# A change to a kernel

A Trainium2 kernel in raw Bass. Each change is traced through the code before it is run; then its result is given, and at the end why.

## The inputs

From the reference program:

~~~python
kernel_name = 'mk_sandwich_d1_jaxref_r4_b998a3'
~~~

The reference program's inputs, by name, type and shape:

~~~text
L0_attn_x: float32 [2, 2048, 256]
L0_attn_in_proj_W: float32 [2048, 256]
L0_attn_in_proj_b: float32 [2048]
L0_attn_conv_w: float32 [512, 4]
L0_attn_conv_b: float32 [512]
L0_attn_dyn_W: float32 [96, 512]
L0_attn_dyn_b: float32 [96]
L0_attn_dt_c: float32 [32]
L0_attn_selB_W: float32 [64, 512]
L0_attn_selC_W: float32 [64, 512]
L0_attn_seldt_W: float32 [32, 512]
L0_attn_beta_W: float32 [32, 512]
L0_attn_beta_b: float32 [32]
L0_attn_rg_W: float32 [32, 512]
L0_attn_rg_b: float32 [32]
L0_attn_ug_W: float32 [32, 512]
L0_attn_ug_b: float32 [32]
L0_attn_Q_W: float32 [1024, 512]
L0_attn_out_W: float32 [256, 512]
L0_attn_D: float32 [512]
L0_attn_rms_w: float32 [256]
L0_attn_gn_w: float32 [512]
L0_attn_gn_b: float32 [512]
L0_ffn_Wr: float32 [256, 8]
L0_ffn_W1: float32 [8, 256, 1024]
L0_ffn_b1: float32 [8, 1024]
L0_ffn_W2: float32 [8, 1024, 256]
L0_ffn_b2: float32 [8, 256]
~~~

## The kernel

This version passes the check below. Parts that the changes do not touch are left out, as marked.

~~~python
from contextlib import ExitStack
import concourse.bass as bass
from concourse import mybir
F32 = mybir.dt.float32
U32 = mybir.dt.uint32
ALU = mybir.AluOpType
ACT = mybir.ActivationFunctionType
AX = mybir.AxisListType
P = 128
B, S, DM, DI, H, HD = 2, 2048, 256, 512, 32, 16
L = S // P
KM, KI = DM // P, DI // P
NCH = S // 512
NSM = 11
E, FF = 8, 1024
FT = FF // P
NV = KI * NCH
NF = NCH * 2 * FT
KR1, KR2, WR = 3, 5, 4
UNITS = [14 + 9 * i // 4 for i in range(L + 1)]
C_CW, C_CB, C_BV, C_BZ, C_D, C_GW, C_GB, C_RMS = 0, 16, 20, 24, 28, 32, 36, 40
NCOL = 42
def build(nc, x, wv, wz, wk, wq, wsm, wo, cols, bk_row, bsm_row, dtc_row, rope, ident_d, group_d,
          wr, w1, b1, w2, b2, out):
    with ExitStack() as ctx:
        def sb(name, shape, dt=F32):
            return ctx.enter_context(nc.sbuf_tensor(name, shape, dt))
        def sem(name):
            return ctx.enter_context(nc.semaphore(name))
        kz = sb("kz", [P, 17408])
        uT = sb("uT", [P, KI * S])
        xnT = sb("xnT", [P, KM, S])
        wshare = sb("wshare", [P, 4608])
        wz_s = sb("wz_s", [P, KM, DI])
        wo_s = sb("wo_s", [P, KI, DM])
        coef = sb("coef", [P, 11 * 512])
        work = sb("work", [P, 7680])
        col = sb("col", [P, NCOL])
        bk_s = sb("bk_s", [1, 2 * DI])
        bsm_s = sb("bsm_s", [P, NSM * H])
        dtc_s = sb("dtc_s", [P, H])
        ident = sb("ident", [P, P])
        group = sb("group", [P, P])
        onerow = sb("onerow", [1, P])
        endf = sb("endf", [P, 12 * H])
        small = sb("small", [P, 576])
        wr_s = sb("wr_s", [P, KM, E])
        idx = sb("idx", [1, 8], U32)
        b2_s = sb("b2_s", [P, 2, DM])
        kap_d = nc.dram_tensor("kap_d", (L, P, 2 * DI), F32).ap()
        x1_d = nc.dram_tensor("x1_d", (P, L, DM), F32).ap()
        ps = ctx.enter_context(nc.psum_tensor("ps", [P, 8, 512], F32))
        def k_ring(slot):
            return kz[:, slot * 1024:(slot + 1) * 1024].rearrange("p (i n) -> p i n", i=2)
        def k1(i):
            return k_ring(i % KR1)
        def k2_slot(j):
            return (0, 2, 1, 3, 4)[j % KR2]
        def k2(j):
            return k_ring(k2_slot(j))
        y_tok = kz[:, 5120:13312].rearrange("p (j n) -> p j n", j=L)
        hid = kz[:, 3072:5120]
        x2T = kz[:, 5120:9216].rearrange("p (k t) -> p k t", k=KM)
        x1_back = kz[:, 5120:9216].rearrange("p (j d) -> p j d", j=L)
        w1_r = [kz[:, 9216 + 1024 * r:9728 + 1024 * r].rearrange("p (k n) -> p k n", k=KM) for r in range(WR)]
        w2_r = [kz[:, 9728 + 1024 * r:10240 + 1024 * r].rearrange("p (f n) -> p f n", f=2) for r in range(WR)]
        r_tok = kz[:, 13312:17408].rearrange("p (j d) -> p j d", j=L)
        VB = 19 * P
        vbuf = [work[:, i * VB:(i + 1) * VB].rearrange("p (j c) -> p j c", c=P) for i in range(2)]
        sall = coef[:].rearrange("p (q j h) -> p q j h", q=NSM, j=L)
        sall_j = coef[:].rearrange("p (q j h) -> p j q h", q=NSM, j=L)
        uT3 = uT[:].rearrange("p (g t) -> p g t", g=KI)
        x_in = uT[:, 0:L * DM].rearrange("p (j d) -> p j d", j=L)
        x_c = uT[:, L * DM:2 * L * DM].rearrange("p (j d) -> p j d", j=L)
        x_re = coef[:, 0:L * DM].rearrange("p (j d) -> p j d", j=L)
        x1_tok = x_re
        wv_s = wshare[:, 0:KM * DI].rearrange("p (k n) -> p k n", k=KM)
        wsm_s = wshare[:, KM * DI:KM * DI + KI * NSM * H].rearrange("p (k n) -> p k n", k=KI)
        wk_s = wshare[:, 2560:4608].rearrange("p (k i n) -> p k i n", k=KM, i=2)
        wq_s = wshare[:, 0:4096].rearrange("p (k i n) -> p k i n", k=KI, i=2)
        cf = coef[:].rearrange("p (q j h) -> p q j h", q=11, j=L)
        G_, H_, RHO, CV, CVS = 0, 4, 8, 9, 10
        PSt = work[:, 0:3072].rearrange("p (a c n) -> p a c n", a=2, c=3)
        tmp = work[:, 3072:7680]
        mt = work[:, 0:3072].rearrange("p (c o g i) -> p c o g i", o=2, g=KI, i=3)
        st6 = small[:, 0:96].rearrange("p (j s) -> p j s", s=6)
        mv = small[:, 96:128].rearrange("p (j s) -> p j s", s=2)
        mean1, rs1 = small[:, 128:144], small[:, 144:160]
        t0, t1, t2 = small[:, 160:176], small[:, 176:192], small[:, 192:208]
        gst6 = small[:, 208:304].rearrange("p (g n s) -> p g n s", g=KI, n=NCH)
        gmv = small[:, 304:312].rearrange("p (g s) -> p g s", s=2)
        gq = small[:, 312:320].rearrange("p (g s) -> p g s", s=2)
        gA, gB, gt = small[:, 320:324], small[:, 324:328], small[:, 328:332]
        gsb = small[:, 332:340].rearrange("p (g s) -> p g s", s=2)
        pool_j = small[:, 340:372].rearrange("p (k j) -> p k j", k=KM)
        pooled = small[:, 372:374]
        lg, mx8, wrow, wbc = small[0:1, 376:384], small[0:1, 384:392], small[0:1, 392:396], small[:, 396:398]
        eps5, eps6 = small[:, 398:399], small[:, 399:400]
        b1_s = small[:, 400:416].rearrange("p (e f) -> p e f", e=2)
        spc = small[:, 416:448]
        sp_t = small[:, 448:480]
        rs2, m2 = small[:, 480:496], small[:, 496:512]
        one_c = small[:, 512:513]
        dd, nb = small[:, 544:560], small[:, 560:576]
        nb1 = mean1
        x_loaded = sem("x_loaded")
        xr_loaded = sem("xr_loaded")
        wa_loaded = sem("wa_loaded")
        wq_loaded = sem("wq_loaded")
        wk_loaded = sem("wk_loaded")
        eb_loaded = sem("eb_loaded")
        w_loaded = [sem(f"w_loaded{r}") for r in range(WR)]
        k_stored = [sem(f"k_stored{r}") for r in range(KR1)]
        k_loaded = [sem(f"k_loaded{r}") for r in range(KR2)]
        x1_ready = sem("x1_ready")
        gn_ready = sem("gn_ready")
        yn_ready = sem("yn_ready")
        xl_ready = sem("xl_ready")
        ln_ready = sem("ln_ready")
        rn_ready = sem("rn_ready")
        fin_ln = sem("fin_ln")
        fn_ready = sem("fn_ready")
        x1_stored = sem("x1_stored")
        x1_loaded = sem("x1_loaded")
        k_ready = sem("k_ready")
        out_stored = sem("out_stored")
        xc_ready = sem("xc_ready")
        xt_ready = sem("xt_ready")
        xt_done = sem("xt_done")
        v_ready = sem("v_ready")
        v_done = sem("v_done")
        conv_done = sem("conv_done")
        u_ready = sem("u_ready")
        sm_ready = sem("sm_ready")
        sm_done = sem("sm_done")
        hd_vec = sem("hd_vec")
        hd_act = sem("hd_act")
        st_vec = sem("st_vec")
        st_act = sem("st_act")
# ... lines 140 to 146 left out
        mt_ready = sem("mt_ready")
        scan_done = sem("scan_done")
        start_ready = sem("start_ready")
        start_used = sem("start_used")
# ... lines 151 to 178 left out
        vec_chain = sem("vec_chain")
        act_chain = sem("act_chain")
        def szb(i):
            return work[:, (i % 2) * 512:(i % 2 + 1) * 512]
        def y2(n):
            return work[:, 2048 + (n % 2) * 2048:2048 + (n % 2 + 1) * 2048].rearrange("p (g t) -> p g t", g=KI)
        def hbuf(i):
            return hid[:, (i % 4) * 512:(i % 4 + 1) * 512]
        def k_stored_count(b, i):
            return 16 * (b * len(range(i % KR1, L - 3, KR1)) + i // KR1 + 1)
        def k_loaded_count(b, j):
            per = len([q for q in range(3, L) if q % KR2 == j % KR2])
            return 16 * (b * per + len([q for q in range(3, j + 1) if q % KR2 == j % KR2]))
        def HS(n):
            return work[:, n * 512:(n + 1) * 512].rearrange("p (j h) -> p j h", j=L)
        block = ctx.enter_context(nc.Block())
        @block.sync
        def _(sp):
            def load(dst, src):
                sp.dma_start(dst, src).then_inc(consts_loaded, 16)
            def load_x(b):
                if b > 0:
                    sp.wait_ge(y2_ready, b * NV)
                sp.dma_start(x_in, x[b].rearrange("(c j) d -> c j d", j=L)).then_inc(x_loaded, 16)
            def load_wa(b):
                if b > 0:
                    sp.wait_ge(kq_ready, b * 2 * L)
                sp.dma_start(wv_s, wv.rearrange("(k p) n -> p k n", p=P)).then_inc(wa_loaded, 16)
                sp.dma_start(wsm_s, wsm.rearrange("(k p) n -> p k n", p=P)).then_inc(wa_loaded, 16)
                sp.dma_start(wk_s, wk.rearrange("(k p) i n -> p k i n", p=P)).then_inc(wk_loaded, 16)
            def load_rope(b):
                if b > 0:
                    sp.wait_ge(kq_used, b * 2 * L)
                sp.dma_start(HS(14), rope[:]).then_inc(rope_loaded, 16)
            def choose_experts(b):
                sp.wait_ge(idx_ready, b + 1)
                chosen = []
                for e in range(2):
                    ex = sp.value_load(idx[0:1, e:e + 1], min_val=0, max_val=E - 1)
                    chosen.append(ex)
                    sp.dma_start(b1_s[:, e], b1[bass.ds(ex, 1)].rearrange("e p f -> p (e f)")
                                 ).then_inc(eb_loaded, 16)
                    sp.dma_start(b2_s[:, e], b2[bass.ds(ex, 1)].to_broadcast([P, DM])).then_inc(eb_loaded, 16)
                return chosen
            def load_pairs(b, chosen, first, last):
                for p in range(first, last):
                    if p >= WR:
                        sp.wait_ge(d_done, b * NF + 2 * (p - WR) + 2)
                    f = 2 * (p % FT)
                    ex, f = chosen[f // FT], f % FT
                    sp.dma_start(w1_r[p % WR], w1[bass.ds(ex, 1)].rearrange("e (k p) n -> p (e k) n", p=P)
                                 [:, :, f * P:(f + 2) * P]).then_inc(w_loaded[p % WR], 16)
                    sp.dma_start(w2_r[p % WR], w2[bass.ds(ex, 1)].rearrange("e (f p) n -> p (e f) n", p=P)
                                 [:, f:f + 2, :]).then_inc(w_loaded[p % WR], 16)
            def pairs_for(units):
                return min(max((units - 1) // 2 + WR, WR), NF // 2)
            load_x(0)
            load(ident[:], ident_d[:])
            load(col[:], cols[:])
            load_wa(0)
            load(bk_s[:], bk_row[:])
            load(bsm_s[:], bsm_row.to_broadcast([P, NSM * H]))
            load(dtc_s[:], dtc_row.to_broadcast([P, H]))
            load(wz_s[:], wz.rearrange("(k p) n -> p k n", p=P))
            load(wo_s[:], wo.rearrange("(k p) n -> p k n", p=P))
# ... lines 244 to 288 left out
        def _(pe):
            mm, tr = nc.tensor.matmul, nc.tensor.transpose
            def normed_x(b):
                for j in range(L):
                    pe.wait_ge(xc_ready, b * L + j + 1)
                    if j >= 2:
                        pe.wait_ge(xt_done, b * L + j - 1)
                    for k in range(KM):
                        t = tr(ps[:, 4 + j % 2, k * P:(k + 1) * P], x_c[:, j, k * P:(k + 1) * P], ident[:])
                    t.then_inc(xt_ready, 1)
            def values(b):
                pe.wait_ge(wa_loaded, b * 32 + 32)
                pe.wait_ge(xt_done, b * L + L)
                for i in range(KI * NCH):
                    g, n = i // NCH, i % NCH
                    if i >= 4:
                        pe.wait_ge(v_done, b * NV + i - 3)
                    for k in range(KM):
                        t = mm(ps[:, i % 4, :], wv_s[:, k, g * P:(g + 1) * P], xnT[:, k, n * 512:(n + 1) * 512],
                               start=(k == 0), stop=(k == KM - 1))
                    t.then_inc(v_ready, 1)
            def head_projections(b):
                pe.wait_ge(u_ready, b * KI + KI)
                for j in range(L):
                    if j >= 2:
                        pe.wait_ge(sm_done, b * L + j - 1)
                    for k in range(KI):
                        t = mm(ps[:, 6 + j % 2, 0:NSM * H], uT3[:, k, j * P:(j + 1) * P], wsm_s[:, k, :],
                               start=(k == 0), stop=(k == KI - 1))
                    t.then_inc(sm_ready, 1)
            def token_u(b, i, j):
                if i >= 2:
                    pe.wait_ge(ut_used, 2 * L * b + i - 1)
                if i == L:
                    pe.wait_ge(mt_ready, b * 2 + 2)
                for g in range(KI):
                    t = tr(ps[:, (2 if i < L else 4) + i % 2, g * P:(g + 1) * P], uT3[:, g, j * P:(j + 1) * P], ident[:])
                t.then_inc(ut_ready, 1)
            def keys(b):
                pe.wait_ge(v_done, b * NV + KI * NCH)
                pe.wait_ge(wk_loaded, b * 16 + 16)
                for i in range(L):
                    j = L - 1 - i
                    token_u(b, i, j)
                    if i >= 1:
                        pe.wait_ge(kq_used, 2 * L * b + i)
                    for c in range(2):
                        o = ps[:, c, :]
                        for k in range(KM):
                            mm(o, xnT[:, k, j * P:(j + 1) * P], wk_s[:, k, c, :], start=(k == 0), stop=False)
                        t = mm(o, onerow[:], bk_s[:, c * DI:(c + 1) * DI], start=False, stop=True)
                    t.then_inc(kq_ready, 1)
                    if b > 0:
                        experts(b - 1, UNITS[i], UNITS[i + 1])
            def turn_ends(b):
                pe.wait_ge(kq_used, 2 * L * b + L)
                pe.wait_ge(ut_used, 2 * L * b + L)
                for o in range(2):
                    pe.wait_ge(end_ready, b * 2 + o + 1)
                    if o:
                        pe.wait_ge(mt_ready, b * 2 + 1)
                    for c in range(3):
                        for g in range(KI):
                            t = tr(ps[:, (3 * o + c) % 4, g * P:(g + 1) * P],
                                   tmp[:, 1536 * o + c * 512 + g * P:1536 * o + c * 512 + (g + 1) * P], ident[:])
                    t.then_inc(end_turned, 1)
            def turn_starts(b):
                pe.wait_ge(scan_done, b + 1)
                hist = tmp[:, 3072:4608].rearrange("p (c g i) -> p i g c", g=KI, i=3)
                for o in range(2):
                    for g in range(KI):
                        t = tr(ps[:, 6 + o, g * P:(g + 1) * P], hist[:, o, g, 0:P], ident[:])
                t.then_inc(start_ready, 1)
            def turn_y(b, j):
                pe.wait_ge(kq_used, 2 * L * b + L + j + 1)
                if j >= 2:
                    pe.wait_ge(yt_done, b * L + j - 1)
                else:
                    pe.wait_ge(start_used, b + 1)
                for g in range(KI):
                    for i in range(2):
                        t = mm(ps[:, 6 + j % 2, g * P:(g + 1) * P], k2(j)[:, i, g * P:(g + 1) * P], ident[:],
                               start=(i == 0), stop=(i == 1))
                t.then_inc(yt_ready, 1)
            def queries(b):
                pe.wait_ge(wq_loaded, b * 16 + 16)
                pe.wait_ge(mt_ready, b * 2 + 2)
                token_u(b, L, 0)
                for j in range(L):
                    if j + 1 < L:
                        token_u(b, L + j + 1, j + 1)
                    if j >= 2:
                        pe.wait_ge(kq_used, 2 * L * b + L + j - 1)
                    for c in range(2):
                        for k in range(KI):
                            t = mm(ps[:, 2 * (j % 2) + c, :], uT3[:, k, j * P:(j + 1) * P], wq_s[:, k, c, :],
                                   start=(k == 0), stop=(k == KI - 1))
                    t.then_inc(kq_ready, 1)
                    if j == 0:
                        turn_starts(b)
                    if j >= 2:
                        turn_y(b, j - 2)
                turn_y(b, L - 2)
                turn_y(b, L - 1)
            def group_sums(b):
                pe.wait_ge(yt_done, b * L + L)
                pe.wait_ge(gq_ready, b + 1)
                mm(ps[:, 6, 0:8], group[:], gq.rearrange("p g s -> p (g s)"),
                   start=True, stop=True).then_inc(gsum_ready, 1)
            def gates_and_output(b):
                pe.wait_ge(kq_used, 2 * L * b + 2 * L)
                pe.wait_ge(ut_used, 2 * L * b + 2 * L)
                def z(n):
                    for g in range(KI):
                        i = n * KI + g
                        if i >= 4:
                            pe.wait_ge(sz_ready, b * NV + i - 3)
                        for k in range(KM):
                            t = mm(ps[:, i % 4, :], wz_s[:, k, g * P:(g + 1) * P],
                                   xnT[:, k, n * 512:(n + 1) * 512], start=(k == 0), stop=(k == KM - 1))
                        t.then_inc(z_ready, 1)
                z(0)
                for n in range(NCH):
                    if n + 1 < NCH:
                        z(n + 1)
                    pe.wait_ge(y2_ready, b * NV + (n + 1) * KI)
# ... lines 415 to 422 left out
            def turn_x2(b):
                for j in range(L):
                    pe.wait_ge(x2_ready, b * L + j + 1)
                    if j >= 2:
                        pe.wait_ge(x2t_done, b * L + j - 1)
                    for k in range(KM):
                        t = tr(ps[:, 6 + j % 2, k * P:(k + 1) * P], r_tok[:, j, k * P:(k + 1) * P], ident[:])
                    t.then_inc(x2t_ready, 1)
            def router(b):
                pe.wait_ge(x2t_done, b * L + L)
                pe.wait_ge(pooled_ready, b + 1)
                for k in range(KM):
                    t = mm(ps[0:1, 6, 0:E], pooled[:, k:k + 1], wr_s[:, k, :], start=(k == 0), stop=(k == KM - 1))
                t.then_inc(logit_ready, 1)
                pe.wait_ge(wrow_ready, b + 1)
                mm(ps[:, 7, 0:2], onerow[:], wrow[:, 0:2], start=True, stop=True).then_inc(wb_ready, 1)
            def experts(b, first, last):
                def up(i):
                    f = i % (2 * FT)
                    p, r, n = i // 2, i // 2 % WR, i // (2 * FT)
                    if i == 0:
                        pe.wait_ge(eb_loaded, b * 64 + 64)
                    pe.wait_ge(w_loaded[r], 32 * (b * (NF // 2 // WR) + p // WR + 1))
                    if i >= 2:
                        pe.wait_ge(h_done, b * NF + i - 1)
                    for k in range(KM):
                        t = mm(ps[:, 4 + i % 2, :], w1_r[r][:, k, (f % 2) * P:(f % 2 + 1) * P],
                               x2T[:, k, n * 512:(n + 1) * 512], start=(k == 0), stop=(k == KM - 1))
                    t.then_inc(h_ready, 1)
                def down(i):
                    f = i % (2 * FT)
                    p, r, n = i // 2, i // 2 % WR, i // (2 * FT)
                    pe.wait_ge(h_done, b * NF + i + 1)
                    pe.wait_ge(w2s_ready, b * (NF // 2) + p + 1)
                    if f == 0 and n > 0:
                        pe.wait_ge(f_used, b * NCH + n)
                    for q in range(4):
                        t = mm(ps[:, 6 + q // 2, (q % 2) * DM:(q % 2 + 1) * DM], hbuf(i)[:, q * P:(q + 1) * P],
                               w2_r[r][:, f % 2, :], start=(f == 0 and q % 2 == 0), stop=(f == 2 * FT - 1),
                               skip_group_check=True)
                    t.then_inc(d_done, 1)
                for i in range(first, last):
                    up(i)
                    if i >= 1:
                        down(i - 1)
                if last == NF:
                    down(NF - 1)
# ... lines 470 to 489 left out
        @block.scalar
        def _(act):
            n_chain = [0]
            af = nc.scalar.activation
            def link(ins):
                n_chain[0] += 1
                ins.then_inc(act_chain, 1)
                act.wait_ge(act_chain, n_chain[0])
            def root(b, k, dst, src, eps):
                act.wait_ge(st_vec, b * 5 + k)
                af(dst, src, ACT.Sqrt, bias=eps).then_inc(st_act, 1)
            def normed_x(b):
                root(b, 1, t1, mv[:, :, 1], eps5)
                root(b, 2, t1, t0, eps6)
                for j in range(L):
                    act.wait_ge(xt_ready, b * L + j + 1)
                    for k in range(KM):
                        t = af(xnT[:, k, j * P:(j + 1) * P], ps[:, 4 + j % 2, k * P:(k + 1) * P], ACT.Copy,
                               scale=col[:, C_RMS + k:C_RMS + k + 1])
                    t.then_inc(xt_done, 1)
            def values_and_u(b):
                for g in range(KI + 1):
                    if g < KI:
                        if g >= 2:
                            act.wait_ge(conv_done, b * KI + g - 1)
                        for n in range(NCH):
                            i = g * NCH + n
                            act.wait_ge(v_ready, b * NV + i + 1)
                            af(vbuf[g % 2][:, 3 + 4 * n:7 + 4 * n, :],
                               ps[:, i % 4, :].rearrange("p (j c) -> p j c", c=P),
                               ACT.Identity, bias=col[:, C_BV + g:C_BV + g + 1]).then_inc(v_done, 1)
                    if g >= 1:
                        act.wait_ge(conv_done, b * KI + g)
                        af(uT3[:, g - 1, :], uT3[:, g - 1, :], ACT.Silu).then_inc(u_ready, 1)
            def heads(b):
                act.wait_ge(hd_vec, b * 5 + 1)
                for t, src in ((HS(0), sall[:, 0]), (HS(1), sall[:, 3]), (sp_t, dtc_s[:])):
                    link(af(t, src, ACT.Abs))
                    link(af(t, t, ACT.Exp, scale=-1.0))
                    af(t, t, ACT.Ln, bias=one_c).then_inc(hd_act, 1)
                af(sall[:, 8:11], sall[:, 8:11], ACT.Sigmoid).then_inc(hd_act, 1)
                act.wait_ge(hd_vec, b * 5 + 2)
                af(HS(4), HS(3), ACT.Abs).then_inc(hd_act, 1)
                act.wait_ge(hd_vec, b * 5 + 3)
                af(HS(9), HS(9), ACT.Ln).then_inc(hd_act, 1)
                act.wait_ge(hd_vec, b * 5 + 4)
                af(HS(9), HS(9), ACT.Tanh, scale=0.5).then_inc(hd_act, 1)
                act.wait_ge(hd_vec, b * 5 + 5)
                af(work[:, 12 * 512:15 * 512], work[:, 9 * 512:12 * 512], ACT.Sqrt).then_inc(hd_act, 1)
            def passes(b):
                act.wait_ge(end_ready, b * 2 + 2)
                for o in range(2):
                    act.wait_ge(end_turned, b * 2 + o + 1)
                    for i in range(3):
                        t = af(mt[:, :, o, :, i].rearrange("p c g -> p g c"),
                               ps[:, (3 * o + i) % 4, :].rearrange("p (g c) -> p g c", g=KI), ACT.Copy)
                    t.then_inc(mt_ready, 1)
                if b > 0:
                    experts(b - 1, UNITS[L], NF)
                    last_root(b - 1)
                    act.wait_ge(out_stored, 16 * b)
                for j in range(L):
                    act.wait_ge(yt_ready, b * L + j + 1)
                    af(y_tok[:, j], ps[:, 6 + j % 2, :], ACT.Copy).then_inc(yt_done, 1)
            def gates_and_norms(b):
                root(b, 3, gt, gt, eps5)
                act.wait_ge(xr_loaded, b * 16 + 16)
                for n in range(NCH):
                    for g in range(KI):
                        i = n * KI + g
                        act.wait_ge(z_ready, b * NV + i + 1)
                        if i >= 2:
                            act.wait_ge(y2_ready, b * NV + i - 1)
                        af(szb(i), ps[:, i % 4, :], ACT.Silu, bias=col[:, C_BZ + g:C_BZ + g + 1]
                           ).then_inc(sz_ready, 1)
                        if i == 0:
                            act.wait_ge(gn_ready, b + 1)
                        yn = y_tok[:, 4 * n:4 * n + 4, g * P:(g + 1) * P]
                        af(yn, yn, ACT.Identity, scale=gA[:, g:g + 1], bias=gB[:, g:g + 1]).then_inc(yn_ready, 1)
                    for j in range(4 * n, 4 * n + 4):
                        af(r_tok[:, j], x_re[:, j], ACT.Identity, scale=rs1[:, j:j + 1], bias=nb1[:, j:j + 1]
                           ).then_inc(xl_ready, 1)
                root(b, 4, t1, mv[:, :, 1], eps5)
                act.wait_ge(ln_ready, b * 2 + 1)
                for j in range(L):
                    af(r_tok[:, j], r_tok[:, j], ACT.Identity, scale=rs2[:, j:j + 1], bias=nb[:, j:j + 1]
                       ).then_inc(rn_ready, 1)
                root(b, 5, t1, mv[:, :, 1], eps5)
                act.wait_ge(ln_ready, b * 2 + 2)
                for j in range(L + 2):
                    if j < L:
                        af(r_tok[:, j], x1_tok[:, j], ACT.Identity, scale=rs2[:, j:j + 1], bias=nb[:, j:j + 1]
                           ).then_inc(x2_ready, 1)
                    if j >= 2:
                        act.wait_ge(x2t_ready, b * L + j - 1)
                        for k in range(KM):
                            t = af(x2T[:, k, (j - 2) * P:(j - 1) * P], ps[:, 6 + j % 2, k * P:(k + 1) * P], ACT.Identity,
                                   accum_out=pool_j[:, k, j - 2:j - 1])
                        t.then_inc(x2t_done, 1)
            def router(b):
                act.wait_ge(idx_ready, b + 1)
                af(wrow[:, 2:3], wrow[:, 3:4], ACT.Exp).then_inc(st_act, 1)
            def experts(b, first, last):
                def evict(n):
                    act.wait_ge(d_done, b * NF + (n + 1) * 2 * FT)
                    for q in range(2):
                        t = af(r_tok[:, 4 * n + 2 * q:4 * n + 2 * q + 2, :],
                               ps[:, 6 + q, :].rearrange("p (j d) -> p j d", j=2), ACT.Copy)
                    t.then_inc(f_used, 1)
                for i in range(first, last):
                    f = i % (2 * FT)
                    p, r, n = i // 2, i // 2 % WR, i // (2 * FT)
                    if i == 0:
                        act.wait_ge(eb_loaded, b * 64 + 64)
                        act.wait_ge(wbc_ready, b + 1)
                    if i % 2 == 0:
                        act.wait_ge(w_loaded[r], 32 * (b * (NF // 2 // WR) + p // WR + 1))
                        af(w2_r[r], w2_r[r], ACT.Copy, scale=wbc[:, f // FT:f // FT + 1]).then_inc(w2s_ready, 1)
                    act.wait_ge(h_ready, b * NF + i + 1)
                    if i >= 4:
                        act.wait_ge(d_done, b * NF + i - 3)
                    af(hbuf(i), ps[:, 4 + i % 2, :], ACT.Gelu, bias=b1_s[:, f // FT, f % FT:f % FT + 1]
                       ).then_inc(h_done, 1)
                    if f == 0 and n > 0:
                        evict(n - 1)
                if last == NF:
                    evict(NCH - 1)
            def last_root(b):
                act.wait_ge(fin_vec, b + 1)
                af(t1, mv[:, :, 1], ACT.Sqrt, bias=eps5).then_inc(fin_act, 1)
                act.wait_ge(fin_ln, b + 1)
                for j in range(L):
                    af(r_tok[:, j], r_tok[:, j], ACT.Identity, scale=rs2[:, j:j + 1], bias=nb[:, j:j + 1]
                       ).then_inc(fn_ready, 1)
            act.wait_ge(consts_loaded, 16 * 9)
# ... lines 625 to 637 left out
        def _(dve):
            n_chain = [0]
            v = nc.vector
            def link(ins):
                n_chain[0] += 1
                ins.then_inc(vec_chain, 1)
                dve.wait_ge(vec_chain, n_chain[0])
            tt, tsc = v.tensor_tensor, v.tensor_scalar
            def stt(o, a, s1, c, op0, op1):
                return v.scalar_tensor_tensor(out=o, in0=a, scalar=s1, in1=c, op0=op0, op1=op1)
            MUL, ADD, SUB, MAX = ALU.mult, ALU.add, ALU.subtract, ALU.max
            def after(n):
                dve.wait_ge(vec_chain, n)
            def mark(ins):
                n_chain[0] += 1
                ins.then_inc(vec_chain, 1)
                return n_chain[0]
            def stats(j, src):
                return mark(v.bn_stats(st6[:, j, :], src))
            def moments(seen):
                mean, var = mv[:, :, 0], mv[:, :, 1]
                after(seen)
                a = mark(tt(mean, st6[:, :, 1], st6[:, :, 4], ADD))
                d = mark(tt(dd, st6[:, :, 1], st6[:, :, 4], SUB))
                q = mark(tt(var, st6[:, :, 2], st6[:, :, 5], ADD))
                after(d)
                d = mark(stt(dd, dd, 0.25, dd, MUL, MUL))
                after(a)
                mark(tsc(mean, mean, 0.5, None, MUL))
                after(d)
                return stt(var, var, 1.0 / DM, dd, MUL, ADD)
            def inverse_std(b, k, seen):
                moments(seen).then_inc(st_vec, 1)
                dve.wait_ge(st_vec, b * 5 + k)
                dve.wait_ge(st_act, b * 6 + k)
                link(v.reciprocal(rs2, t1))
                stt(nb, mv[:, :, 0], -1.0, rs2, MUL, MUL).then_inc(ln_ready, 1)
            def normed_x(b):
# ... lines 676 to 685 left out
                dve.wait_ge(st_act, b * 6 + 2)
                link(v.reciprocal(t2, t1))
                link(tt(t2, t2, rs1, MUL))
                for j in range(L):
                    tsc(x_c[:, j, :], x_in[:, j, :], mv[:, j, 0:1], t2[:, j:j + 1], SUB, MUL).then_inc(xc_ready, 1)
                link(stt(nb1, mv[:, :, 0], -1.0, rs1, MUL, MUL))
            def convolution(b):
                for g in range(KI):
                    dve.wait_ge(v_done, b * NV + (g + 1) * NCH)
                    V, acc = vbuf[g % 2], uT3[:, g, :].rearrange("p (j c) -> p j c", c=P)
                    link(v.memset(V[:, 0:3, 0:1], 0.0))
                    link(v.tensor_copy(V[:, 0:3, 1:P], V[:, L:L + 3, 0:P - 1]))
                    w = lambda k: col[:, C_CW + 4 * g + k:C_CW + 4 * g + k + 1]
                    link(tsc(acc, V[:, 3:19, :], w(3), col[:, C_CB + g:C_CB + g + 1], MUL, ADD))
                    for k in (2, 1):
                        link(stt(acc, V[:, k:k + L, :], w(k), acc, MUL, ADD))
                    stt(acc, V[:, 0:L, :], w(0), acc, MUL, ADD).then_inc(conv_done, 1)
                    dve.wait_ge(conv_done, b * KI + g + 1)
            def heads(b):
# ... lines 705 to 723 left out
                link(v.reciprocal(HS(5), HS(5)))
                link(tt(HS(5), HS(5), spc.unsqueeze(1).to_broadcast([P, L, H]), MUL))
                link(tt(HS(5), HS(5), HS(1), ADD))
                link(stt(HS(6), HS(5), 0.5, HS(0), MUL, MUL))
# ... lines 728 to 771 left out
                link(tt(HS(1), HS(1), HS(5), MUL))
                link(v.tensor_copy(work[:, 3072:3584 + 512].rearrange("p (q j h) -> p q j h", q=2, j=L)[:, :, 0], work[:, 0:1024].rearrange("p (q j h) -> p q j h", q=2, j=L)[:, :, 0]))
                for j in range(1, L):
                    o = work[:, 3072:4096].rearrange("p (q j h) -> p q j h", q=2, j=L)
                    prod = work[:, 1024:1088].rearrange("p (q h) -> p q h", q=2)
                    link(tt(prod, o[:, :, j - 1], HS(0)[:, j:j + 1].to_broadcast([P, 2, H]), MUL))
                    link(tt(HS(3)[:, 0], o[:, 1, j - 1], HS(1)[:, j], MUL))
                    link(tt(HS(3)[:, 1], o[:, 0, j - 1], HS(1)[:, j], MUL))
                    link(tt(o[:, 0, j], prod[:, 0], HS(3)[:, 0], SUB))
                    link(tt(o[:, 1, j], prod[:, 1], HS(3)[:, 1], ADD))
                C, Sn = HS(6), HS(7)
                link(v.memset(HS(8)[:, L - 1], 1.0))
# ... lines 784 to 802 left out
                for c in range(2):
                    link(tt(ef[:, :, c], ef[:, :, 2], HS(5)[:, 0:1].to_broadcast([P, 4, H]), MUL))
            def by_head(ap, n):
                return ap.rearrange("p i (h d) -> p i h d", h=H) if n else ap.rearrange("p (h d) -> p h d", h=H)
            def wide(ap):
                return ap.unsqueeze(len(ap.shape)).to_broadcast([*ap.shape, HD])
            def pass_1(b):
                X = tmp[:, 0:2048].rearrange("p (a i n) -> p a i n", a=2, i=2)
                g = tmp[:, 2048:3072].rearrange("p (a n) -> p a n", a=2)
                Z = tmp[:, 3072:4096].rearrange("p (a n) -> p a n", a=2)
                vs = [tmp[:, 4096:4608], wshare[:, 2048:2560]]
                R = wshare[:, 0:2048].rearrange("p (a i n) -> p a i n", a=2, i=2)
                at = {}
                def rotate(i, a):
                    if i >= 1:
                        dve.wait_ge(k_ready, b * L + i)
                    K = by_head(ps[:, 0:2, :], 1)
                    if a == 0:
                        dve.wait_ge(kq_ready, 2 * L * b + i + 1)
                        at["r0"] = mark(tt(by_head(R[:, 0], 1), K, wide(cf[:, G_:G_ + 2, L - 1 - i]), MUL))
                    else:
                        tt(by_head(R[:, 1], 1), K, wide(cf[:, G_ + 2:G_ + 4, L - 1 - i]), MUL).then_inc(kq_used, 1)
                def rotated(i):
                    after(at["r0"])
                    dve.wait_ge(kq_used, 2 * L * b + i + 1)
                    if i >= KR1:
                        dve.wait_ge(k_stored[i % KR1], k_stored_count(b, i - KR1))
                    tt(k1(i), R[:, :, 0], R[:, :, 1], ADD).then_inc(k_ready, 1)
                def value(i):
                    dve.wait_ge(ut_ready, 2 * L * b + i + 1)
                    if i >= 2:
                        after(at["z"])
                    tt(by_head(vs[i % 2], 0), by_head(ps[:, 2 + i % 2, :], 0), wide(cf[:, CVS, L - 1 - i]), MUL).then_inc(ut_used, 1)
                def summed():
                    after(at["z"])
                    at["sum"] = mark(tt(PSt[:, :, 2], PSt[:, :, 2], Z, ADD))
                rotate(0, 0)
                rotate(0, 1)
                value(0)
                rotated(0)
                rotate(1, 0)
                k = k1(0)
                dve.wait_ge(k_ready, b * L + 1)
                at["x"] = mark(tt(X, k.unsqueeze(2).to_broadcast([P, 2, 2, DI]),
                                  k.unsqueeze(1).to_broadcast([P, 2, 2, DI]), MUL))
                rotate(1, 1)
                value(1)
                after(at["x"])
                mark(tsc(PSt[:, 0, 0], X[:, 0, 0], -1.0, 1.0, MUL, ADD))
                mark(tsc(PSt[:, 1, 1], X[:, 1, 1], -1.0, 1.0, MUL, ADD))
                mark(tsc(PSt[:, 0, 1], X[:, 0, 1], -1.0, None, MUL))
                at["p"] = mark(tsc(PSt[:, 1, 0], X[:, 1, 0], -1.0, None, MUL))
                dve.wait_ge(ut_used, 2 * L * b + 1)
                at["z"] = at["sum"] = mark(tt(PSt[:, :, 2], k, vs[0].unsqueeze(1).to_broadcast([P, 2, DI]), MUL))
                rotated(1)
                for i in range(1, L):
                    k = k1(i)
                    kb = k.unsqueeze(1).to_broadcast([P, 2, 2, DI])
                    more = i + 1 < L
                    after(at["p"])
                    dve.wait_ge(k_ready, b * L + i + 1)
                    at["x"] = mark(tt(X, PSt[:, :, 0:2], kb, MUL))
                    if i >= 2:
                        summed()
                    if more:
                        rotate(i + 1, 0)
                    after(at["x"])
                    at["g"] = mark(tt(g, X[:, :, 0], X[:, :, 1], ADD))
                    if more:
                        rotate(i + 1, 1)
                    after(at["g"])
                    at["x"] = mark(tt(X, g.unsqueeze(2).to_broadcast([P, 2, 2, DI]), kb, MUL))
                    if more:
                        rotated(i + 1)
                    after(at["x"])
                    at["p"] = mark(tt(PSt[:, :, 0:2], PSt[:, :, 0:2], X, SUB))
                    if more:
                        value(i + 1)
                    dve.wait_ge(ut_used, 2 * L * b + i + 1)
                    after(at["sum"])
                    at["z"] = mark(tt(Z, g, vs[i % 2].unsqueeze(1).to_broadcast([P, 2, DI]), MUL))
                summed()
                after(at["sum"])
            def chunk_scan(b):
                ef = endf[:].rearrange("p (o a c h) -> p o a c h", o=2, a=2, c=3)
                for o in range(2):
                    X = tmp[:, o * 1536:o * 1536 + 3072].rearrange("p (a c n) -> p a c n", a=2, c=3)
                    for a in range(2):
                        link(tt(by_head(X[:, a], 1), by_head(PSt[:, a], 1), wide(ef[:, o, a]), MUL))
                    tt(X[:, 0], X[:, 0], X[:, 1], ADD).then_inc(end_ready, 1)
                    dve.wait_ge(end_ready, b * 2 + o + 1)
                hist = tmp[:, 3072:4608].rearrange("p (c g i) -> p c g i", g=KI, i=3)
                prod = small[:, 520:544].rearrange("p (o g i) -> p o g i", o=2, g=KI)
                link(v.memset(hist, 1.0))
                link(v.memset(hist[:, 0, :, 0:2], 0.0))
                dve.wait_ge(mt_ready, b * 2 + 2)
                for c in range(P - 1):
                    link(tt(prod, mt[:, c], hist[:, c].unsqueeze(1).to_broadcast([P, 2, KI, 3]), MUL))
                    link(v.tensor_reduce(hist[:, c + 1, :, 0:2].rearrange("p g o -> p o g"), prod, AX.X, ADD))
                v.tensor_copy(hist[:, 0, :, 2], hist[:, 1, :, 2]).then_inc(scan_done, 1)
                dve.wait_ge(scan_done, b + 1)
            def pass_2(b):
                st = work[:, 0:1024].rearrange("p (i n) -> p i n", i=2)
                sr = work[:, 1024:2048].rearrange("p (i n) -> p i n", i=2)
                Y = tmp[:, 0:1024].rearrange("p (i n) -> p i n", i=2)
                e, vh = tmp[:, 1024:1536], tmp[:, 1536:2048]
                X = tmp[:, 2048:4096].rearrange("p (a i n) -> p a i n", a=2, i=2)
                at = {}
                def value(j):
                    dve.wait_ge(ut_ready, 2 * L * b + L + j + 1)
                    if j >= 1:
                        after(at["e"])
                    tt(by_head(vh, 0), by_head(ps[:, 4 + j % 2, :], 0), wide(cf[:, CV, j]), MUL).then_inc(ut_used, 1)
                def turn(j, i):
                    after(at["st"])
                    at["o"] = mark(tt(by_head(X[:, i], 1), by_head(st, 1), wide(cf[:, H_ + 2 * i:H_ + 2 * i + 2, j]), MUL))
                def turned(j):
                    after(at["o"])
                    at["o"] = mark(tt(X[:, :, 0], X[:, :, 0], X[:, :, 1], ADD))
                def query(j):
                    after(at["o"])
                    dve.wait_ge(kq_ready, 2 * L * b + L + j + 1)
                    tt(k2(j), X[:, :, 0], ps[:, 2 * (j % 2):2 * (j % 2) + 2, :], MUL).then_inc(kq_used, 1)
                dve.wait_ge(start_ready, b + 1)
                v.tensor_copy(st, ps[:, 6:8, :]).then_inc(start_used, 1)
                value(0)
                dve.wait_ge(start_used, b + 1)
                at["st"] = n_chain[0]
                for j in range(L):
                    k = k2(j)
                    after(at["st"])
                    if j >= 3:
                        dve.wait_ge(k_loaded[j % KR2], k_loaded_count(b, j))
                    mark(tt(by_head(sr[:, 0], 0), by_head(st[:, 0], 0), wide(cf[:, RHO, j]), MUL))
                    at["sr"] = mark(tt(by_head(sr[:, 1], 0), by_head(st[:, 1], 0), wide(cf[:, RHO, j]), MUL))
                    if j >= 1:
                        turn(j - 1, 0)
                    after(at["sr"])
                    at["y"] = mark(tt(Y, k, sr, MUL))
                    if j >= 1:
                        turn(j - 1, 1)
                    after(at["y"])
                    at["e"] = mark(tt(e, Y[:, 0], Y[:, 1], ADD))
                    if j >= 1:
                        turned(j - 1)
                    after(at["e"])
                    dve.wait_ge(ut_used, 2 * L * b + L + j + 1)
                    at["e"] = mark(tt(e, vh, e, SUB))
                    if j >= 1:
                        query(j - 1)
                    after(at["e"])
                    at["y"] = mark(tt(Y, k, e.unsqueeze(1).to_broadcast([P, 2, DI]), MUL))
                    after(at["y"])
                    at["st"] = mark(tt(st, sr, Y, ADD))
                    if j + 1 < L:
# ... lines 958 to 966 left out
            def group_stats(b, n):
                dve.wait_ge(yt_done, b * L + 4 * n + 4)
                for g in range(KI):
                    link(v.bn_stats(gst6[:, g, n, :], y_tok[:, 4 * n:4 * n + 4, g * P:(g + 1) * P]))
# ... lines 971 to 987 left out
            def residual(b, n):
                for j in range(4 * n, 4 * n + 4):
                    dve.wait_ge(xl_ready, b * L + j + 1)
                    dve.wait_ge(o_ready, b * L + j + 1)
                    tt(r_tok[:, j], r_tok[:, j], ps[:, 4 + j % 2, 0:DM], ADD).then_inc(o_used, 1)
                    if j > 0:
                        dve.wait_ge(o_used, b * L + j)
                        seen = stats(j - 1, r_tok[:, j - 1])
                if n == NCH - 1:
                    dve.wait_ge(o_used, b * L + L)
                    seen = stats(L - 1, r_tok[:, L - 1])
                return seen
            def gates_and_norms(b):
                def gated(i):
                    return work[:, 1024 + (i % 2) * 512:1536 + (i % 2) * 512]
                def gate(i):
                    n, g = i // KI, i % KI
                    dve.wait_ge(yn_ready, b * NV + i + 1)
                    if i >= 2:
                        dve.wait_ge(y2_ready, b * NV + i - 1)
                    return mark(tt(gated(i).rearrange("p (j c) -> p j c", c=P),
                                   y_tok[:, 4 * n:4 * n + 4, g * P:(g + 1) * P],
                                   szb(i).rearrange("p (j c) -> p j c", c=P), MUL))
                def skip(i):
                    n, g = i // KI, i % KI
                    stt(y2(n)[:, g, :], uT3[:, g, n * 512:(n + 1) * 512], col[:, C_D + g:C_D + g + 1], gated(i), MUL, ADD).then_inc(y2_ready, 1)
                for n in range(NCH):
                    if n >= 2:
                        dve.wait_ge(o_ready, b * L + 4 * (n - 1))
                    for g in range(KI):
                        t = gate(KI * n + g)
                        if g > 0:
                            after(t - 1)
                            skip(KI * n + g - 1)
                    after(t)
                    skip(KI * n + KI - 1)
                    if n >= 1:
# ... lines 1025 to 1034 left out
            def router(b):
                dve.wait_ge(x2t_done, b * L + L)
                link(v.tensor_reduce(pooled, pool_j, AX.X, ADD))
                tsc(pooled, pooled, 1.0 / S, None, MUL).then_inc(pooled_ready, 1)
                dve.wait_ge(pooled_ready, b + 1)
# ... lines 1040 to 1053 left out
            def expert_norm(b):
# ... lines 1055 to 1059 left out
                for j in range(L):
                    dve.wait_ge(f_used, b * NCH + j // 4 + 1)
                    t = mark(tt(r_tok[:, j], r_tok[:, j], b2c, ADD))
                    if j > 0:
                        after(t - (2 if j > 1 else 1))
                        stats(j - 1, r_tok[:, j - 1])
                after(t)
                moments(stats(L - 1, r_tok[:, L - 1])).then_inc(fin_vec, 1)
                dve.wait_ge(fin_vec, b + 1)
# ... lines 1069 to 1097 left out
def program(nc, arrays):
    def dram(name, a):
        return nc.dram_tensor(f"in_{name}", a.shape, F32, kind="ExternalInput").ap()
    args = {name: dram(name, a) for name, a in arrays.items()}
    out = nc.dram_tensor("out", (B, S, DM), F32, kind="ExternalOutput").ap()
    build(nc, **args, out=out)
# ... lines 1104 to 1109 left out
    def by_component(w):
        return np.moveaxis(w.reshape(-1, 2, w.shape[-1]), 1, 0)
    def tiles(v):
        return v.reshape(-1, P).T
# ... lines 1114 to 1139 left out
~~~

## The check

Each version is built for the chip and then run in the instruction-level simulator with its race detector on. The run must end, and the outputs must be finite and agree with the reference within bounds. A version can fail by a data race, a semaphore race, a deadlock, NaN or inf, wrong values, a read of memory that it has not written, or a refusal by the build. The simulator fills memory that was never written with NaN and refuses most reads of bytes that still belong to an earlier tile. The race detector takes semaphore waits and drains, with what follows from them, as order. Queue order serves between TensorE's matmuls and transposes, except in the row-tile case below; on another engine it does not order a compute instruction's write after an earlier compute instruction's read, whatever the distance. It also counts as data races, when nothing orders them, two engines on one PSUM bank and 32-partition quadrant, reads included; two matmuls from different row tiles of one tiling mode into one bank and quadrant; and two Pool instructions in which different Q7 cores both read or both write the same 16 partitions, the cores being counted from each operand's start partition. A wait on an engine's compute instruction covers its earlier compute instructions. Most reads of SBUF or PSUM bytes last written under another tensor's name are refused, padding included.

## Change 1, to the kernel above

~~~diff
--- before.py
+++ after.py
@@ -82,7 +82,11 @@
         G_, H_, RHO, CV, CVS = 0, 4, 8, 9, 10
         PSt = work[:, 0:3072].rearrange("p (a c n) -> p a c n", a=2, c=3)
         tmp = work[:, 3072:7680]
-        mt = work[:, 0:3072].rearrange("p (c o g i) -> p c o g i", o=2, g=KI, i=3)
+        NB, NS = 16, P // 16
+        mt = work[:, 0:3072].rearrange("p (o i m) -> p o i m", o=2, i=3)
+        mts = work[:, 0:3072].rearrange("p (o i q s) -> p o i q s", o=2, i=3, s=NS)
+        starts = tmp[:, 3072:4096].rearrange("p (o m) -> p o m", o=2)
+        firsts = tmp[:, 4096:4288].rearrange("p (m q) -> p m q", m=3)
         st6 = small[:, 0:96].rearrange("p (j s) -> p j s", s=6)
         mv = small[:, 96:128].rearrange("p (j s) -> p j s", s=2)
         mean1, rs1 = small[:, 128:144], small[:, 144:160]
@@ -354,10 +358,9 @@
                     t.then_inc(end_turned, 1)
             def turn_starts(b):
                 pe.wait_ge(scan_done, b + 1)
-                hist = tmp[:, 3072:4608].rearrange("p (c g i) -> p i g c", g=KI, i=3)
                 for o in range(2):
                     for g in range(KI):
-                        t = tr(ps[:, 6 + o, g * P:(g + 1) * P], hist[:, o, g, 0:P], ident[:])
+                        t = tr(ps[:, 6 + o, g * P:(g + 1) * P], starts[:, o, g * P:(g + 1) * P], ident[:])
                 t.then_inc(start_ready, 1)
             def turn_y(b, j):
                 pe.wait_ge(kq_used, 2 * L * b + L + j + 1)
@@ -541,8 +544,7 @@
                 for o in range(2):
                     act.wait_ge(end_turned, b * 2 + o + 1)
                     for i in range(3):
-                        t = af(mt[:, :, o, :, i].rearrange("p c g -> p g c"),
-                               ps[:, (3 * o + i) % 4, :].rearrange("p (g c) -> p g c", g=KI), ACT.Copy)
+                        t = af(mt[:, o, i], ps[:, (3 * o + i) % 4, :], ACT.Copy)
                     t.then_inc(mt_ready, 1)
                 if b > 0:
                     experts(b - 1, UNITS[L], NF)
@@ -891,15 +893,51 @@
                         link(tt(by_head(X[:, a], 1), by_head(PSt[:, a], 1), wide(ef[:, o, a]), MUL))
                     tt(X[:, 0], X[:, 0], X[:, 1], ADD).then_inc(end_ready, 1)
                     dve.wait_ge(end_ready, b * 2 + o + 1)
-                hist = tmp[:, 3072:4608].rearrange("p (c g i) -> p c g i", g=KI, i=3)
-                prod = small[:, 520:544].rearrange("p (o g i) -> p o g i", o=2, g=KI)
-                link(v.memset(hist, 1.0))
-                link(v.memset(hist[:, 0, :, 0:2], 0.0))
+                M = mts
+                blocks = KI * NB
+                prod = [tmp[:, 384 * o:384 * (o + 1)].rearrange("p (m i q) -> p m i q", m=2, i=3) for o in range(2)]
+                part = tmp[:, 768:896].rearrange("p (o q) -> p o q", o=2)
+                link(v.memset(firsts[:, 2], 1.0))
+                f4 = firsts.rearrange("p m (g k) -> p g k m", g=KI)
+                m4 = M[:, :, :, :, NS - 1].rearrange("p o i (g k) -> p o g k i", g=KI)
+                mark(v.memset(f4[:, :, 0, 0:2], 0.0))
                 dve.wait_ge(mt_ready, b * 2 + 2)
-                for c in range(P - 1):
-                    link(tt(prod, mt[:, c], hist[:, c].unsqueeze(1).to_broadcast([P, 2, KI, 3]), MUL))
-                    link(v.tensor_reduce(hist[:, c + 1, :, 0:2].rearrange("p g o -> p o g"), prod, AX.X, ADD))
-                v.tensor_copy(hist[:, 0, :, 2], hist[:, 1, :, 2]).then_inc(scan_done, 1)
+                done = n_chain[0]
+                for s in range(1, NS):
+                    after(done)
+                    for o in range(2):
+                        p = mark(tt(prod[o], M[:, o, 0:2, :, s].unsqueeze(2).to_broadcast([P, 2, 3, blocks]),
+                                    M[:, :, :, :, s - 1], MUL))
+                    for o in range(2):
+                        after(p - 1 + o)
+                        a = mark(tt(part[:, o], prod[o][:, 0, 2], M[:, o, 2, :, s], ADD))
+                        if o == 0:
+                            a0 = a
+                    for o in range(2):
+                        done = mark(tt(M[:, o, 0:2, :, s], prod[o][:, 0, 0:2], prod[o][:, 1, 0:2], ADD))
+                    for o in range(2):
+                        done = mark(tt(M[:, o, 2, :, s], part[:, o], prod[o][:, 1, 2], ADD))
+                small_p = small[:, 520:544].rearrange("p (o g i) -> p o g i", o=2, g=KI)
+                for k in range(NB - 1):
+                    after(n_chain[0])
+                    link(tt(small_p, m4[:, :, :, k], f4[:, :, k].unsqueeze(1).to_broadcast([P, 2, KI, 3]), MUL))
+                    mark(v.tensor_reduce(f4[:, :, k + 1, 0:2].rearrange("p g o -> p o g"), small_p, AX.X, ADD))
+                after(n_chain[0])
+                s4 = starts.rearrange("p o (q s) -> p o q s", s=NS)
+                apart = [tmp[:, 896 * o:896 * (o + 1)].rearrange("p (m q s) -> p m q s", m=2, s=NS - 1) for o in range(2)]
+                for o in range(2):
+                    t = mark(tt(apart[o], M[:, o, 0:2, :, 0:NS - 1],
+                                firsts[:, 0:2].unsqueeze(3).to_broadcast([P, 2, blocks, NS - 1]), MUL))
+                mark(v.tensor_copy(s4[:, :, :, 0], firsts[:, 0:2]))
+                for o in range(2):
+                    after(t - 1 + o)
+                    t2 = mark(tt(apart[o][:, 0], apart[o][:, 0], apart[o][:, 1], ADD))
+                    if o == 0:
+                        first = t2
+                after(first)
+                mark(tt(s4[:, 0, :, 1:NS], apart[0][:, 0], M[:, 0, 2, :, 0:NS - 1], ADD))
+                after(t2)
+                tt(s4[:, 1, :, 1:NS], apart[1][:, 0], M[:, 1, 2, :, 0:NS - 1], ADD).then_inc(scan_done, 1)
                 dve.wait_ge(scan_done, b + 1)
             def pass_2(b):
                 st = work[:, 0:1024].rearrange("p (i n) -> p i n", i=2)
~~~

### Trace

**Step 1. Hunks in order.**
- Views: `mt` changes from (c o g i) to (o i m). `mts` splits m into (q s) with s=8 over the same `work[:, 0:3072]`. `starts` is tmp 3072..4096 and `firsts` is tmp 4096..4288.
- PE `turn_starts`: reads `starts[:, o, g*P:(g+1)*P]` instead of `hist`, into banks 6 and 7.
- ACT `passes`: copies a whole bank into `mt[:, o, i]`, with `mt_ready` unchanged.
- DVE `chunk_scan`: the serial scan of 127 trips becomes 7 in-block compositions, 15 block steps and a final expansion. It touches `mts`, which it overwrites in place, tmp 0..1792, `firsts`, `starts`, small 520..544, `vec_chain` and `scan_done`, and waits for `mt_ready`.

**Step 2. Sizes and shapes.**
`mt` is 2*3*512 = 3072. Since NS = 128/16 = 8, q runs over 64 = KI*NB. `prod[o]` is 2*3*64 = 384, so the pair fills tmp 0..768. `part` is 128, tmp 768..896. `apart[o]` is 2*64*7 = 896, so the pair fills 0..1792. `firsts` is 3*64 = 192. tmp has 4608 columns, and every view fits. All are fp32 in SBUF, and the new operations are VectorE operations starting at partition 0, so quadrants agree. Each has at most three free dimensions, like the existing `X` operands.

**Step 3. Does ACT write `mt` in the order that the scan reads?**
The PE puts transpose g at bank columns g*128..g*128+127, so bank column m = g*128 + c. `mt[:, o, i]` takes 512 columns from 512. With m = q*8 + s, q = g*16 + k and c = 8k + s. The old copy put the same value at (c, o, g, i). ACT first waits for `end_ready` at b*2+2, which covers the DVE reads of PSt, whose bytes `mt` reuses. The indices agree.

**Step 4. Can `prod` overwrite tmp while the PE is turning the ends?**
The PE reads tmp 0..3072. DVE executes `dve.wait_ge(mt_ready, b * 2 + 2)` before the first `prod`. ACT's second increment follows `end_turned` at 2b+2. That closes it. The `firsts` memsets precede this wait, but tmp 4096..4288 is outside what the PE reads. The last reader there is the ADD of X for o=1, covered by the `end_ready` wait. The second memset writes rows 0 and 1 of `firsts`, and the first writes row 2, so they are disjoint.

**Step 5. Is the composition algebraically right?**
The old step is h(c+1) = A_c h(c) + b_c. `prod[o][m,i]` = M[o,m,s] * M[m,i,s-1]. Entries i=0,1 are summed over m, giving the new A. For i=2, prod[0] + prod[1] + M[o,2,s] gives the new b. Trip s=1 composes chunks 0 and 1 of each block, s=4 extends to five, and s=7 covers all eight. The values are right if every access lands in order.

**Step 6. Semaphore order within one trip of the s loop.**
Let `done` = D. After `after(D)` the marks are:
- D+1: `prod[0]`. D+2: `prod[1]`, so p = D+2.
- `after(D+1)`, then D+3: `part[:, 0]` from `prod[0][:, 0, 2]` and `M[:, 0, 2, :, s]`.
- `after(D+2)`, then D+4: `part[:, 1]` from `prod[1][:, 0, 2]` and `M[:, 1, 2, :, s]`.
- D+5 and D+6: write `M[:, o, 0:2, :, s]`.
- D+7: writes `M[:, 0, 2, :, s]` from `part[:, 0]` and `prod[0]`.
- D+8: writes `M[:, 1, 2, :, s]` from `part[:, 1]` and `prod[1]`.

Are D+5 and D+6 safe? They read the prods and overwrite elements that D+1 and D+2 read. The latest wait is D+2, which covers both. The part instructions read only index 2 of i. Closed.

Is D+7 safe? It overwrites `M[:, 0, 2, :, s]`, which D+3 reads. The highest value waited for is D+2. No `after` stands in the third or fourth inner loop. The name `a0`, which records D+3, is never used. So nothing waited for covers the D+3 read. The same holds for D+8 against D+4.

**Step 7. Could queue order close that?**
By the check, queue order on an engine other than TensorE does not order a write after an earlier read, whatever the distance. Four instructions apart does not help. The read of `part[:, 0]` at D+7 after its write at D+3 also lacks a wait. The Trainium skill's VectorE page says that its DRAIN is not a data-visibility fence, and measures stale same-engine reads between adjacent operations, while an intervening operation removed them there. That read is the weaker suspicion; the unwaited write after the read of M is enough by itself. A mark only increments `vec_chain`. The next trip's `after(done)` comes after D+8 and orders nothing before it. With b=0, s=1 it occurs first, s=4 is identical with D larger by 24, and s=7 is the last.

**Step 8. Block steps.**
`after(n_chain[0])` at k=0 waits for D+8 of the last trip. `m4[:, :, :, k]` is [P,2,4,3], matching `small_p` and the broadcast `f4`. The multiply is linked before the reduce, and each reduce is waited for at the next k or after k=14. Steps k=0, 7 and 14 write block starts 1, 8 and 15. The constant row is written by the linked memset. Closed.

**Step 9. Expansion.**
The apart marks are t-1 and t, and the copy is t+1. Each in-place sum waits for its own product. `after(first)` precedes output 0, and `after(t2)` precedes output 1. For c = 8k+s with s≥1, the start is prefix s-1 applied to `firsts`. For s=0 it is the copy. All 1024 columns of `starts` get written before `scan_done`, so the PE reads written bytes. The old broadcast sources' 127 trips are gone, but the first and last waits (`mt_ready`, `scan_done`) remain.

**Step 10. Later reuse.**
`pass_2` puts X over tmp 2048..4096, including `starts`, but waits for `start_ready` first. st and sr overwrite `mt` bytes only after `scan_done` has covered its readers. `load_rope` uses tmp 4096..4608, which the former `hist` also covered. Its wait and its consumer belong to the head stage; part of heads is left out and adds no printed fault.

**Step 11. Weighing.**
Algebra, shapes, space and cross-engine waits hold, and no wait can starve. The fault is the write to `M[:, o, 2, :, s]` with no wait covering the preceding `part` instruction's read of the same elements. It is present on every schedule, from the first trip in the first batch. In-order simulation would probably still give right numbers, so the race detector should be what stops this version: a data race is forecast.

Verdict before the run: it fails with a data race (chance of passing: 5 in 100).

### Result

The version failed with a data race.

~~~text
RaceCondition: Single-core race (core 0)
READ(work) without proper synchronization with prior op WRITE(work) which is DVE instruction #417, but this READ is only synchronized with DVE instructions through #416.
Prior Instruction I-6035 : DVE TensorTensor wait:S[vec_chain]>=321 out=[dt.float32@work_set+3840:[[7680, 128], [1, 64]]] in=[dt.float32@work_set+3200:[[7680, 128], [1, 64]], dt.float32@work_set+1025:[[7680, 128], [8, 64]]] op=AluOpType.add  update:S[vec_chain]++1
Current Instruction I-6040 : DVE TensorTensor out=[dt.float32@work_set+1025:[[7680, 128], [8, 64]]] in=[dt.float32@work_set+3840:[[7680, 128], [1, 64]], dt.float32@work_set+3392:[[7680, 128], [1, 64]]] op=AluOpType.add  update:S[vec_chain]++1
~~~

## Trying a fix

Step 6 found the missing wait and step 7 its read half. I-6040 is D+7 at s=1: it reads `part[:, 0]` at work_set+3840, written by #417, I-6035, which is D+3. Each final write needs `after(a0 + o)`, covering D+3 or D+4.

~~~diff
--- before.py
+++ after.py
@@ -917,4 +917,5 @@
                         done = mark(tt(M[:, o, 0:2, :, s], prod[o][:, 0, 0:2], prod[o][:, 1, 0:2], ADD))
                     for o in range(2):
+                        after(a0 + o)
                         done = mark(tt(M[:, o, 2, :, s], part[:, o], prod[o][:, 1, 2], ADD))
                 small_p = small[:, 520:544].rearrange("p (o g i) -> p o g i", o=2, g=KI)
~~~

D+7 now waits for D+3 and D+8 for D+4, so both the reads of `part` and the overwrites of the constant row are ordered in all seven trips. The waits add no mark, so no count shifts, and they name earlier instructions, so they cannot deadlock. The block steps and the expansion recount cleanly. What remains is a slip there, or a rounding difference from the regrouped products, that the first race hid. Chance of passing: 91 in 100.

The patched version passed the check.

The pass confirms that the two waits order both hazards and that the regrouped scan agrees with the reference; the patched version was not run on a chip. It cures the fault without excess order: D+7 waits for D+3 and D+8 for D+4. "Each final write needs `after(a0 + o)`" is too strong, since one `after(a)` before that loop would also do.

## Why change 1 failed

The rule comes from the message: a read needs a wait or an explicit drain that covers the earlier write, even on the same engine, as here on DVE. The check adds the rule for a write after a read. The original scan used `link` on each instruction of its loop.

On a chip, the Trainium skill's VectorE page measures stale reads between consecutive operations, removed by one intervening operation. Here three stand between, so likely only the checker objects (not run).

The trace in hindsight. Step 6 decided it, and its count of eight marks per trip holds, as does the 24 from s=1 to s=4. Step 7 calls the read of `part[:, 0]` "the weaker suspicion", and step 11 names only the write over `M[:, o, 2, :, s]`. The message reports the `part` read, on the same instruction pair and through the same missing wait. That is a misranking, since both hazards stand. The result settles that, for the check, a distance of four does not excuse a read after a write. Whether the failing version's numbers would have been right stays untested; the patched version's agree with the reference. Step 10 left the rope consumer open because part of heads is left out. It places the rope load's wait in the head stage too, but that wait is printed in `load_rope`: `sp.wait_ge(kq_used, b * 2 * L)` covers the previous batch's last query, which comes after its scan. The patched version has neither hazard.

To carry over. When a DVE loop changes from `link` to `mark` with selective `after`, write down for each instruction the highest mark waited for and compare it with the producer of every input and the last reader and last writer of every output. A recorded mark that no `after` uses, such as `a0`, is the place to look first.
